# A change to a kernel

A Trainium2 kernel in raw Bass. Each change is traced through the code before it is run; then its result is given, and at the end why.

## The inputs

From the reference program:

~~~python
kernel_name = 'mk_prb_d1_jaxref_r4_6e888b'
~~~

The reference program's inputs, by name, type and shape:

~~~text
L0_attn_x: float32 [8, 1024, 256]
L0_attn_Wq: float32 [256, 256]
L0_attn_bq: float32 [256]
L0_attn_Wk: float32 [256, 256]
L0_attn_bk: float32 [256]
L0_attn_Wv: float32 [256, 256]
L0_attn_bv: float32 [256]
L0_attn_Wo: float32 [256, 256]
L0_attn_bo: float32 [256]
L0_ffn_Wg: float32 [256, 8]
L0_ffn_W1: float32 [8, 256, 352]
L0_ffn_W2: float32 [8, 256, 352]
L0_ffn_W3: float32 [8, 352, 256]
L0_ffn_Ws1: float32 [256, 704]
L0_ffn_Ws2: float32 [256, 704]
L0_ffn_Ws3: float32 [704, 256]
~~~

## The kernel

This version passes the check below. Parts that the changes do not touch are left out, as marked.

~~~python
from contextlib import ExitStack
import numpy as np
import concourse.bass as bass
from concourse import mybir
F32 = mybir.dt.float32
F32R = mybir.dt.float32r
I32 = mybir.dt.int32
ALU = mybir.AluOpType
ACT = mybir.ActivationFunctionType
AX = mybir.AxisListType
P = 128
NB, S, D = 8, 1024, 256
N = NB * S
NH, HD = 16, 16
NE, HE = 8, 352
HC = ((0, 128), (128, 128), (256, 96))
GT = 512
NG = N // GT
NT = N // P
BT = 256
NBLK = (2 * N - NE) // BT + NE
NSLOT = NBLK * BT
NCMP = N // BT
NPAIR = NB * NH // 2
NUP = 3 * NBLK
RAW = 4 * HE + 3 * D
W2_AT, W3_AT = 2 * HE, 4 * HE
PIECES = ((0, W2_AT), (W2_AT, W3_AT), (W3_AT, RAW))
SX = 2 * D
SHARED = (((0, SX), (SX, 2 * SX), (2 * SX, 3 * SX)), ((0, SX), (SX, 2 * SX), (2 * SX, 3 * SX)),
          ((0, 4 * P), (4 * P, 6 * P), (6 * P, 10 * P)))
SHARED_LOADS = (3, 3, 7)
SCALE = float(HD) ** -0.5
EPS = 1e-5
FIRST = 5
PAIR_AT = (2, 6, 11, 13)
V_AT = 10
NPAD = 8
UNITS = (1, 5), (1, 3, 5, 7), (1, 2, 3, 5, 6, 7), (1, 3)
MAX_BANKS = (2, 3, 7)
CUTS = (0, 352, 672, 2 * 512)
ORDER = "SuSuSuPSuSuSuPSuSuP"
FIRST_STEP = "SuSuSuLSuSuLSuSuLSu"
DOUBLE = (2, 6, 10, 14)
KMAX, KEXP = 52, 54
NPT = 8
SCAT_AT = 26
SEMS = (
    "c_ident c_bor c_wq c_wk c_wv c_w c_ali c_one c_pad c_r x0 x1 x2 x3 xn0 xn1 xn2 qh0 qh1 ql0 ql1 vs0 vs1 op0 op1 op2 op3 md0 md1 mx0 mx1 "
    "vst asd sdw asb ox0 ox1 zero wd xg0 xg1 sc0 sc1 wb0 wb1 wb2 xs0 xs1 xs2 xs3 yr0 yr1 xr0 xr1 oro ga0 ga1 ga2 ga3 res "
    "xt qkmm vmm mxmm smm pv obmm rtmm sct gmm up down sdn "
    "wsplh woh xh qkh vev exp acc1 rte rtc wsh sch sg hh yev och "
    "wspll bq wol ob st ag ve norm xl qkl mxred m16 mtr rcp rt rtw wslv scl hf hl ocl s1 gf fin "
    "nhalf rstd lgc pad vcp ones zmem mng mnh mnl nrm rg rtd rtm rtp rtb rts wslp xb ya"
).split()
class Turn:
    def __init__(self, e, sem):
        self.e, self.sem, self.seen = e, sem, {}
    def wait_ge(self, name, value):
        if value > self.seen.get(name, 0):
            self.seen[name] = value
            self.e.wait_ge(self.sem[name], value)
class Order:
    def run(self):
        self.begin()
        self.stats(0, 0)
        self.stats(0, 1)
        for half in range(2):
            self.norm(0, half)
        self.split_weights()
        self.columns(0)
        self.stats(1, 0)
        self.stats(1, 1)
        self.split_wo()
        self.pad(0)
        self.stats(2, 0)
        for half in range(2):
            self.norm(1, half)
        self.stats(2, 1)
        n = 0
        rows0 = 0
        for g in range(NG):
            if g + 3 < NG:
                self.stats(g + 3, 0)
            if g + 2 < NG:
                self.norm(g + 2, 0)
            if 0 < g and g + 1 < NG:
                self.columns(g + 1)
            self.pad(g + 1)
            if g == 0:
                self.ones_rows()
            for o in range(8 if g < NG - 1 else 5):
                if o < 4:
                    self.project_qk(g, o)
                else:
                    self.project_v(g, o - 4)
                if o == 4 and g == 0:
                    self.columns(1)
                if o == 7 and g == 0:
                    self.output_bias()
                if o == 1 and g + 2 < NG:
                    self.norm(g + 2, 1)
                if o == 3 and g + 3 < NG:
                    self.stats(g + 3, 1)
                if o == 3:
                    self.store_qk(g)
                if g >= FIRST and o in UNITS[max(g - NG + 4, 0)]:
                    for i in range(2):
                        self.max_unit(n, MAX_BANKS[n % 3])
                        n += 1
            if g < NG - 1:
                self.finish_v(g)
            if 0 <= g - V_AT < 2:
                self.load_v(0, g - V_AT)
                self.spread_v(0, g - V_AT)
            if rows0 == 1:
                self.place_rows(0)
            if rows0 or n >= 36:
                rows0 += 1
                if rows0 == 1:
                    self.max_rows(0)
            for r in range(4):
                if 0 <= g - PAIR_AT[r] < 2:
                    for i in range(2):
                        self.load_pair(r, 2 * (g - PAIR_AT[r]) + i)
        for s in range(8 * NPAIR):
            n = self.attention(s, n)
            if s % 8 == 0 and NPAIR - 5 <= s // 8 < NPAIR - 2:
                self.gather_weights(s // 8 - NPAIR + 5)
                self.load_slots(s // 8 - NPAIR + 5)
            if s == 8 * NPAIR - 8:
                self.load_slots(3)
            if s >= 8 * NPAIR - 8 and s % 8 in (2, 4, 6):
                self.split_block(0, s % 8 // 2 - 1)
        self.slot_columns(0)
        for s in range(8 * NPAIR, 8 * NPAIR + 2):
            n = self.attention(s, n)
        self.block_up(0, 0)
        self.split_block(1, 0)
        for b in range(NBLK):
            if b:
                self.block_up(b, 0)
            if b < NBLK - 1:
                self.slot_columns(b + 1)
            self.block_up(b, 1)
            if b == 0:
                self.heads(NPAIR - 1, 1)
            if b:
                self.block_down(b - 1)
            if b == NBLK - 1:
                self.group_columns(0)
            self.block_up(b, 2)
            if b + 3 <= NBLK + 2:
                self.gather_weights(b + 3)
            if b + 4 < NBLK:
                self.load_slots(b + 4)
            if b < 2:
                self.heads(NPAIR - 1, b + 2)
            if b == NBLK - 2:
                self.load_rows(0)
                self.load_rows(1)
                self.load_o(0)
                self.load_res(0)
        self.shared_up(0, 0)
        self.block_down(NBLK - 1)
        for x in (1, 2):
            for i in range(3):
                self.split_block(NBLK + x, i)
        for j in range(4):
            self.gather_rows(0, j)
        for g in range(NG + 1):
            if 0 < g < NG:
                self.shared_up(g, 0)
            if g >= 1:
                self.shared_down(g - 1)
            if g < NG:
                self.shared_up(g, 1)
                self.o_columns(g)
                self.shared_up(g, 2)
            if 1 <= g < NG:
                self.load_res(g)
                for j in range(4):
                    self.gather_rows(g, j)
            if g < NG:
                if g + 1 < NG:
                    self.load_o(g + 1)
                self.shared_up(g, 3)
                if g + 1 < NG:
                    self.group_columns(g + 1)
                self.shared_up(g, 4)
                self.shared_up(g, 5)
                if g + 2 < NG:
                    self.load_rows(g + 2)
        self.end()
    def attention(self, s, n):
        r, kc = divmod(s, 8)
        if s % 2 == 0:
            i = v = last = 0
            for c in FIRST_STEP if s == 0 else ORDER:
                if c == "L":
                    last += 1
                    self.project_v(NG - 1, last)
                elif c == "S":
                    if r < NPAIR:
                        self.scores(r, kc + i // 4, i // 2 % 2, i % 2)
                    i += 1
                elif c == "u":
                    if n < 32 * NPAIR:
                        self.max_unit(n)
                        n += 1
                else:
                    if v == 0 and kc == 4 and r + 1 < NPAIR:
                        self.max_rows(r + 1)
                    if s >= 2:
                        self.values(*divmod(s - 2, 8), v)
                    v += 1
            if s == 0:
                self.finish_v(NG - 1)
                self.begin_heads()
            if kc == 0:
                self.next_pair(r)
            elif kc == 6 and r + 1 < NPAIR:
                self.place_rows(r + 1)
            if kc >= 4 and r >= 1:
                self.heads(r - 1, kc // 2 - 1)
        if r % 2 == 0 and r // 2 < NE and kc == 1:
            self.pack_expert(r // 2)
        if s % 2 and s // 2 < NBLK:
            self.clear_slots(s // 2, 32 * r + 4 * kc)
        g, half = divmod(r - SCAT_AT, 2)
        if 0 <= g < NG and kc % 2:
            self.scatter_rows(g, 4 * half + kc // 2, 32 * r + 4 * kc)
        if kc == 3 and half == 0 and 0 <= g + 1 < NG:
            self.load_group(g + 1)
        if r % 8 in (3, 5) and r < NPAIR - 8:
            if kc == 1:
                self.load_v(r // 8 + 1, r % 8 // 4)
            elif kc == 7:
                self.spread_v(r // 8 + 1, r % 8 // 4)
        if s % 4 == 3:
            self.route(s // 4)
        return n
    def next_pair(self, r):
        if r >= 1:
            self.heads(r - 1, 0)
        for i in range(4):
            if 1 <= r and r + 3 < NPAIR:
                self.load_pair(r + 3, i)
        if r >= 2:
            self.heads(r - 2, 3)
    def begin(self): pass
    def stats(self, g, half): pass
    def split_weights(self): pass
    def norm(self, g, half): pass
    def columns(self, g): pass
    def split_wo(self): pass
    def pad(self, i): pass
    def ones_rows(self): pass
    def project_qk(self, g, o): pass
    def project_v(self, g, j): pass
    def output_bias(self): pass
    def store_qk(self, g): pass
    def finish_v(self, g): pass
    def max_unit(self, n, bank=None): pass
    def max_rows(self, r): pass
    def place_rows(self, r): pass
    def load_v(self, b, f): pass
    def spread_v(self, b, f): pass
    def load_pair(self, r, i): pass
    def begin_heads(self): pass
    def scores(self, r, kc, hh, half): pass
    def values(self, r, kc, v): pass
    def heads(self, r, i): pass
    def pack_expert(self, e): pass
    def clear_slots(self, b, n): pass
    def load_group(self, g): pass
    def scatter_rows(self, g, i, n): pass
    def route(self, i): pass
    def gather_weights(self, b): pass
    def load_slots(self, b): pass
    def split_block(self, b, i): pass
    def slot_columns(self, b): pass
    def block_up(self, b, hc): pass
    def block_down(self, b): pass
    def group_columns(self, g): pass
    def load_rows(self, g): pass
    def load_o(self, g): pass
    def load_res(self, g): pass
    def shared_up(self, g, j): pass
    def shared_down(self, g): pass
    def gather_rows(self, g, j): pass
    def o_columns(self, g): pass
    def end(self): pass
class Ring(Order):
    def __init__(self):
        self.turns = []
        self.run()
    def max_unit(self, n, bank=None):
        if bank is None:
            self.turns.append(("max", n))
    def route(self, i):
        if i == 15:
            self.turns += [("count", 0), ("count", 1)]
    def bank(self, what, i):
        return 4 + self.turns.index((what, i)) % 4
def rows(w):
    return w.rearrange("(c p) n -> p c n", p=P)
def unit(n):
    r, u = divmod(n, 32)
    if r < 2:
        return r, 1 - u % 2, u // 4, u // 2 % 2
    return r, 1 - u // 2 % 2, u // 4, u % 2
def up_index(g, j):
    return NUP + 6 * g + j
def pieces(b):
    return PIECES if b < NBLK else SHARED[b - NBLK]
def loads(b):
    return 16 * (b // 3 + 1) if b < NBLK else 16 * (b // 3 + SHARED_LOADS[b - NBLK])
def build(nc, t, out):
    ctx = ExitStack()
    with ctx:
        sem = {n: ctx.enter_context(nc.semaphore("s_" + n)) for n in SEMS}
        def sbuf(stack, name, shape, dt=F32):
            return stack.enter_context(nc.sbuf_tensor(name, shape, dt))
        def dram(name, shape):
            return nc.dram_tensor(name, shape, F32).ap()
        ps = ctx.enter_context(nc.psum_tensor("ps", [P, 8, 512], F32))
# ... lines 328 to 360 left out
        OPS = sbuf(ctx, "OPS", [P, 12 * S], F32R)
        QO = OPS[:, 0:4 * S].rearrange("p (k n) -> p k n", k=4)
        KO = OPS[:, 4 * S:8 * S].rearrange("p (k n) -> p k n", k=4)
        VB = sbuf(ctx, "VB", [P, 8 * S])
        vb = VB[:, :].rearrange("p (b c n) -> p b c n", b=2, c=8)
        A = ExitStack()
# ... lines 367 to 371 left out
        xt = sbuf(A, "xt", [P, 4, 4, D])
        stats = sbuf(A, "stats", [P, 2, 4, 6])
        mv = sbuf(A, "mv", [P, 2, 4, 2])
        veps = sbuf(A, "veps", [P, 2, 4])
        rstd = sbuf(A, "rstd", [P, 2, 4])
        xn = sbuf(A, "xn", [P, 3, 4, D])
        XH, XL = (sbuf(A, n, [P, 2, 2, GT], F32R) for n in ("XH", "XL"))
# ... lines 379 to 384 left out
        B = ExitStack()
# ... lines 386 to 406 left out
        C = ExitStack()
        OH, OL = (sbuf(C, n, [P, 2, GT], F32R) for n in ("OH", "OL"))
        sbuf(C, "sparec", [P, 2048])
        WR = [sbuf(C, f"WR{i}c", [P, RAW]) for i in range(3)]
        WB = [sbuf(C, "WB0c", [P, 2 * RAW], F32R)]
# ... lines 412 to 414 left out
        CH = OPS[:, 8192:10240].rearrange("p (b c n) -> p b c n", b=2, c=2)
        CL = OPS[:, 10240:12288].rearrange("p (b c n) -> p b c n", b=2, c=2)
        HH = OPS[:, 0:4096].rearrange("p (s n) -> p s n", s=8)
        HL = OPS[:, 4096:8192].rearrange("p (s n) -> p s n", s=8)
# ... lines 419 to 426 left out
        def pt(n):
            s = n % NPT
            return pta[:, s, :] if s < NPT // 2 else ptb[:, s - NPT // 2, :]
        def xslot(b):
            return xr[:, b // 2 % 2, 2 * (b % 2):2 * (b % 2) + 2, :]
        def over_tiles(a):
            return a.rearrange("p (u e) -> p u e", u=1).broadcast_to([P, NT, NE])
        def over_experts(a):
            return a.rearrange("p (n u) -> p n u", u=1).broadcast_to([P, NT, NE])
        def projections_over(w):
            w.wait_ge("lgc", NG)
            w.wait_ge("vmm", 4 * NG)
            w.wait_ge("wol", 1)
            for k in range(2):
                w.wait_ge(f"qh{k}", 16 * NG // 2)
                w.wait_ge(f"ql{k}", 16 * NG // 2)
                w.wait_ge(f"vs{k}", 16 * NG // 2)
            for k in range(3):
                w.wait_ge(f"xn{k}", 16 * len(range(k, NG, 3)))
        def attention_over(w):
            for k in range(2):
                w.wait_ge(f"ox{k}", 16 * NPAIR // 2)
            w.wait_ge("acc1", NPAIR)
            w.wait_ge("vcp", 2 * NB)
        class Tensor(Order):
            def __init__(self, e):
                self.e, self.w = e, Turn(e, sem)
            def mm(self, o, l, r, start, stop):
                return self.e.matmul(o, l, r, start=start, stop=stop)
            def mm3(self, o, ks, start=True, stop=True):
                n = 3 * len(ks)
                i = 0
                for lh, ll, rh, rl in ks:
                    for l, r in ((ll, rh), (lh, rl), (lh, rh)):
                        last = self.mm(o, l, r, start and i == 0, stop and i == n - 1)
                        i += 1
                return last
            def turn(self, o, in_):
                return self.e.transpose(o, in_, ident[:, :])
            def columns(self, g):
                w = self.w
                w.wait_ge("c_ident", 16)
                w.wait_ge("norm", 2 * g + 2)
                w.wait_ge("xh", g)
                w.wait_ge("xl", g)
                for c in range(2):
                    for j in range(4):
                        last = self.turn(ps[:, c, j * P:(j + 1) * P], xn[:, g % 3, j, c * P:(c + 1) * P])
                last.then_inc(sem["xt"], 1)
            def project_bank(self, i):
                g, o = divmod(i - 3, 8)
                if i >= 3 and o < 4:
                    self.w.wait_ge("qkh", 4 * g + o + 1)
                    self.w.wait_ge("qkl", 4 * g + o + 1)
                elif i >= 3:
                    self.w.wait_ge("vev", 4 * g + o - 3)
                return 4 + i % 3
            def project_qk(self, g, o):
                k, c0 = g % 2, (o % 2) * P
                self.w.wait_ge("xh", g + 1)
                self.w.wait_ge("xl", g + 1)
                self.w.wait_ge("wspll", 3)
                bank = self.project_bank(8 * g + o)
                self.mm3(ps[:, bank, :], [(Wqk["h"][:, o // 2, c, c0:c0 + P], Wqk["l"][:, o // 2, c, c0:c0 + P],
                                           XH[:, k, c, :], XL[:, k, c, :]) for c in range(2)]).then_inc(sem["qkmm"], 1)
            def project_v(self, g, j):
                k = g % 2
                if g < NG - 1 or j == 0:
                    bank = self.project_bank(8 * g + 4 + j)
                else:
                    bank = 3
                    self.w.wait_ge("mxred", ring.turns[0][1])
                    self.w.wait_ge("vev", 4 * g + j)
                self.mm3(ps[:, bank, 0:D + NE], [(XH[:, k, c, j * P:(j + 1) * P], XL[:, k, c, j * P:(j + 1) * P],
                                                  Wv["h"][:, c, :], Wv["l"][:, c, :])
                                                 for c in range(2)]).then_inc(sem["vmm"], 1)
            def output_bias(self):
                self.w.wait_ge("c_w", 64)
                for c in range(2):
                    q = self.mm(ps[:, 3, 0:D], bvc[:, c:c + 1].broadcast_to([P, P]), Wost[:, c, :], c == 0, c == 1)
                q.then_inc(sem["obmm"], 1)
# ... lines 508 to 522 left out
            def max_unit(self, n, bank=None):
                r, hh, i, half = unit(n)
                k, h0 = r % 4, 64 * hh
                self.w.wait_ge(f"op{k}", 256 * (r // 4 + 1))
                if bank is None:
                    bank = self.ring_bank("max", n)
                else:
                    self.w.wait_ge("mxred", n - 2)
                self.mm(ps[:, bank, :], QO[h0:h0 + KMAX, k, i * P:(i + 1) * P],
                        KO[h0:h0 + KMAX, k, half * GT:(half + 1) * GT], True, True).then_inc(sem["mxmm"], 1)
            def scores(self, r, kc, hh, half):
                k, h0, n = r % 4, 64 * hh, 32 * r + 4 * kc + 2 * hh + half
                self.w.wait_ge(f"op{k}", 256 * (r // 4 + 1))
                self.w.wait_ge(f"mx{r % 2}", 32 * (r // 2 + 1))
                if n < 3:
                    self.w.wait_ge("xh", NG)
                    self.w.wait_ge("xl", NG)
                if n == 2:
                    self.w.wait_ge("mxred", ring.turns[0][1])
                self.w.wait_ge("exp", n - 2)
                self.mm(ps[:, n % 3, :], KO[h0:h0 + KEXP, k, kc * P:(kc + 1) * P],
                        QO[h0:h0 + KEXP, k, half * GT:(half + 1) * GT], True, True).then_inc(sem["smm"], 1)
            def values(self, r, kc, v):
                b, j = divmod(r, NH // 2)
                for c in range(kc, kc + 2):
# ... lines 548 to 556 left out
                    for hh in range(2):
                        for half in range(2):
                            g4 = 2 * hh + half
                            done = self.mm(ps[32 * g4:32 * g4 + 32, 3, at],
                                           vb[:, b % 2, c, 32 * (2 * j + hh):32 * (2 * j + hh) + 32],
                                           pt(n + hh)[:, half * GT:(half + 1) * GT][:, at], c == 0 and v == 0,
                                           c == 7 and v == 2)
                    if at.stop == GT:
                        done.then_inc(sem["pv"], 1)
            def route(self, i):
                if i != 15:
                    return
                flat = rt["eq"][:, :, :].rearrange("p n e -> p (n e)")
                self.w.wait_ge("rtm", 1)
                self.w.wait_ge("c_r", 32)
                self.w.wait_ge("ones", 1)
                b0 = self.ring_bank("count", 0)
                self.mm(ps[:, b0, :], tri[:, :], flat, True, True)
                b1 = self.ring_bank("count", 1)
                self.mm(ps[:, b1, :], onesm[:, :], flat, True, True).then_inc(sem["rtmm"], 1)
            def slot_columns(self, b):
                k = b % 2
                self.w.wait_ge(f"xs{b % 4}", 16 * (b // 4 + 1))
                if b < 2:
                    self.w.wait_ge("exp", 32 * NPAIR)
                self.w.wait_ge("sch", b - 1)
                self.w.wait_ge("scl", b - 1)
                for c in range(2):
                    for j in range(2):
                        q = self.turn(ps[:, k, (2 * c + j) * P:(2 * c + j + 1) * P], xslot(b)[:, j, c * P:(c + 1) * P])
                q.then_inc(sem["sct"], 1)
            def operands(self, xh, xl, wt, at, hn):
                return [(wt[:, at + c * HE:at + c * HE + hn], wt[:, RAW + at + c * HE:RAW + at + c * HE + hn],
                         xh[:, c, :], xl[:, c, :]) for c in range(2)]
# ... lines 591 to 622 left out
            def group_columns(self, g):
                b = NBLK + g
                self.w.wait_ge(f"xr{b % 2}", 16 * (g // 2 + 1))
                self.w.wait_ge("sch", b)
                self.w.wait_ge("scl", b)
                self.w.wait_ge("och", g)
                self.w.wait_ge("ocl", g)
                for c in range(2):
                    for j in range(4):
                        q = self.turn(ps[:, c, j * P:(j + 1) * P], xr[:, b % 2, j, c * P:(c + 1) * P])
                q.then_inc(sem["sct"], 1)
# ... lines 634 to 654 left out
            def shared_operands(self, xh, xl, wt, at, step):
                return [(wt[:, at + c * step:at + c * step + P], wt[:, RAW + at + c * step:RAW + at + c * step + P],
                         xh[:, c, :], xl[:, c, :]) for c in range(2)]
# ... lines 658 to 684 left out
        class Scalar(Order):
            def __init__(self, e):
                self.e, self.w = e, Turn(e, sem)
            def begin(self):
                e = self.e
                e.dma_start(Wst[:, 0, :, :], rows(t["Wq"])).then_inc(sem["c_wq"], 16)
                e.dma_start(Wst[:, 1, :, :], rows(t["Wk"])).then_inc(sem["c_wk"], 16)
                e.dma_start(Wvst[:, :, 0:D], rows(t["Wv"])).then_inc(sem["c_wv"], 16)
                e.dma_start(Wvst[:, :, D:D + NE], rows(t["Wg"])).then_inc(sem["c_wv"], 16)
            def split_weights(self):
                e = self.e
                self.w.wait_ge("c_wq", 16)
                e.activation(Wqk["h"][:, 0, :, :], Wst[:, 0, :, :], ACT.Copy, scale=SCALE).then_inc(sem["wsplh"], 1)
                self.w.wait_ge("c_wk", 16)
                e.copy(Wqk["h"][:, 1, :, :], Wst[:, 1, :, :]).then_inc(sem["wsplh"], 1)
                self.w.wait_ge("c_wv", 32)
                e.copy(Wv["h"][:, :, :], Wvst[:, :, :]).then_inc(sem["wsplh"], 1)
            def split_wo(self):
                self.w.wait_ge("c_w", 64)
                self.e.copy(WoH[:, :, :], Wost).then_inc(sem["woh"], 1)
            def columns(self, g):
                self.w.wait_ge("vmm", 4 * (g - 1))
                self.w.wait_ge("xt", g + 1)
                self.e.copy(XH[:, g % 2, :, :], ps[:, 0:2, :]).then_inc(sem["xh"], 1)
            def project_qk(self, g, o):
                k, bank = g % 2, 4 + (8 * g + o) % 3
                self.w.wait_ge("bq", 1)
                self.w.wait_ge("wol", 1)
                self.w.wait_ge(f"qh{k}", 16 * (g // 2))
                self.w.wait_ge(f"ql{k}", 16 * (g // 2))
                self.w.wait_ge("qkmm", 4 * g + o + 1)
                self.e.activation(qkH[:, k, o, :], ps[:, bank, :], ACT.Identity,
                                  bias=bqk[:, o:o + 1]).then_inc(sem["qkh"], 1)
            def project_v(self, g, j):
                k, bank = g % 2, 4 + (8 * g + 4 + j) % 3 if g < NG - 1 or j == 0 else 3
                self.w.wait_ge(f"vs{k}", 16 * (g // 2))
                self.w.wait_ge("lgc", g - 1)
                if g == 1:
                    self.w.wait_ge("obmm", 1)
                self.w.wait_ge("vmm", 4 * g + j + 1)
                self.e.copy(vs[:, k, j, :], ps[:, bank, 0:D + NE]).then_inc(sem["vev"], 1)
            def scores(self, r, kc, hh, half):
                m, n = 16 * r + 2 * kc + hh, 32 * r + 4 * kc + 2 * hh + half
                if m % NPT >= NPT // 2:
                    for k in range(2):
                        self.w.wait_ge(f"qh{k}", 16 * NG // 2)
                        self.w.wait_ge(f"ql{k}", 16 * NG // 2)
                self.w.wait_ge("pv", m // 2 - 3)
                self.w.wait_ge("smm", n + 1)
                self.e.activation(pt(m)[:, half * GT:(half + 1) * GT], ps[:, n % 3, :], ACT.Exp).then_inc(sem["exp"], 1)
            def values(self, r, kc, v):
                if kc == 6 and v == 2:
                    projections_over(self.w)
                    self.w.wait_ge(f"ox{r % 2}", 16 * (r // 2))
                    self.w.wait_ge("pv", 8 * (r + 1))
                    self.e.copy(accs[:, r % 2, :], ps[:, 3, :]).then_inc(sem["acc1"], 1)
            def route(self, i):
                if i == 11:
                    self.w.wait_ge("rtd", 1)
                    self.e.activation(rs["s"][:, :], rs["s"][:, :], ACT.Exp).then_inc(sem["rte"], 1)
                elif i == 15:
                    self.w.wait_ge("rtmm", 1)
                    for j, counts in enumerate((rt["rk"], rt["pa"])):
                        self.e.copy(counts[:, :, :].rearrange("p n e -> p (n e)"), ps[:, ring.bank("count", j), :]
                                    ).then_inc(sem["rtc"], 1)
            def split_block(self, b, i):
                if b > NBLK + 2:
                    return
                lo, hi = pieces(b)[i]
                self.w.wait_ge(f"wb{b % 3}", loads(b))
                self.w.wait_ge("down", b - 2)
                if b in (1, 2):
                    self.w.wait_ge("acc1", NPAIR)
                    self.w.wait_ge("zero", 16 * NBLK)
                    self.w.wait_ge("wd", 80 * NE)
                self.e.copy(WB[b % 3][:, lo:hi], WR[b % 3][:, lo:hi]).then_inc(sem["wsh"], 1)
            def slot_columns(self, b):
                k = b % 2
                self.w.wait_ge("up", 3 * (b - 1))
                self.w.wait_ge("sct", b + 1)
                self.e.copy(CH[:, k, :, 0:BT], ps[:, k, :].rearrange("p (c n) -> p c n", c=2)).then_inc(sem["sch"], 1)
            def block_up(self, b, hc):
                hn, n = HC[hc][1], 3 * b + hc
                s, k, bank = n % 8, n % 4, 2 + n % 4
                self.w.wait_ge("hf", n - 3)
                self.w.wait_ge("up", n + 1)
                self.e.activation(sgq[0:hn, k, :], ps[0:hn, bank, 0:BT], ACT.Silu).then_inc(sem["sg"], 1)
                if b or hc:
                    self.split_block(b + 1, hc)
                self.w.wait_ge("down", (n - 8) // 3 + 1)
                self.w.wait_ge("hf", n + 1)
                self.e.copy(HH[0:hn, s, 0:BT], hfq[0:hn, k, :]).then_inc(sem["hh"], 1)
            def block_down(self, b):
                k, bank = b % 2, 6 + b % 2
                self.w.wait_ge(f"yr{k}", 16 * (b // 2))
                self.w.wait_ge("down", b + 1)
                self.e.copy(yr[:, k, 0:2, :].rearrange("p j d -> p (j d)"), ps[:, bank, :]).then_inc(sem["yev"], 1)
            def group_columns(self, g):
                b = NBLK + g
                self.w.wait_ge("up", NUP + 6 * (g - 1) if g > 1 else 3 * (b - 1))
                self.w.wait_ge("sct", b + 1)
                self.e.copy(CH[:, b % 2, :, :], ps[:, 0:2, :]).then_inc(sem["sch"], 1)
            def o_columns(self, g):
                self.w.wait_ge("sdn", 4 * g)
                self.w.wait_ge("oro", 32 * (g + 1))
                self.e.copy(OH[:, :, :], orow[:, :, :]).then_inc(sem["och"], 1)
# ... lines 791 to 809 left out
        class Vector(Order):
            def __init__(self, e):
                self.e, self.w = e, Turn(e, sem)
            def stats(self, g, half):
                e, k = self.e, g % 2
                self.w.wait_ge(f"x{g % 4}", 16 * (g // 4 + 1))
                for j in (2 * half, 2 * half + 1):
                    q = e.bn_stats(stats[:, k, j, :], xt[:, g % 4, j, :])
                q.then_inc(sem["st"], 1)
                if half:
                    self.w.wait_ge("st", 2 * g + 2)
                    for j in range(4):
                        q = e.bn_aggr(mv[:, k, j, :], stats[:, k, j, :])
                    q.then_inc(sem["ag"], 1)
                    self.w.wait_ge("ag", g + 1)
                    e.tensor_scalar(veps[:, k, :], mv[:, k, :, 1], EPS, None, ALU.add).then_inc(sem["ve"], 1)
            def split_weights(self):
                e = self.e
                self.w.wait_ge("wsplh", 1)
                e.scalar_tensor_tensor(Wqk["l"][:, 0, :, :], Wst[:, 0, :, :], SCALE, Wqk["h"][:, 0, :, :].bitcast(F32),
                                       ALU.mult, ALU.subtract).then_inc(sem["wspll"], 1)
                self.w.wait_ge("wsplh", 2)
                e.tensor_tensor(Wqk["l"][:, 1, :, :], Wst[:, 1, :, :], Wqk["h"][:, 1, :, :].bitcast(F32),
                                ALU.subtract).then_inc(sem["wspll"], 1)
                self.w.wait_ge("wsplh", 3)
                e.tensor_tensor(Wv["l"][:, :, :], Wvst[:, :, :], Wv["h"][:, :, :].bitcast(F32),
                                ALU.subtract).then_inc(sem["wspll"], 1)
            def split_wo(self):
                e = self.e
                self.w.wait_ge("c_w", 64)
                e.tensor_scalar(bqk[:, 0:2], bqk[:, 0:2], SCALE, None, ALU.mult).then_inc(sem["bq"], 1)
                self.w.wait_ge("woh", 1)
                e.tensor_tensor(WoL[:, :, :], Wost, WoH[:, :, :].bitcast(F32), ALU.subtract).then_inc(sem["wol"], 1)
            def output_bias(self):
                self.w.wait_ge("c_bor", 16)
                self.w.wait_ge("obmm", 1)
                self.e.tensor_tensor(bor[:, :], ps[:, 3, 0:D], bor[:, :], ALU.add).then_inc(sem["ob"], 1)
            def norm(self, g, half):
                k, n = g % 2, g % 3
                self.w.wait_ge("rstd", g + 1)
                self.w.wait_ge("xt", g - 2)
                self.w.wait_ge(f"xn{n}", 16 * (g // 3))
                for j in (2 * half, 2 * half + 1):
                    q = self.e.tensor_scalar(xn[:, n, j, :], xt[:, g % 4, j, :], mv[:, k, j, 0:1],
                                             rstd[:, k, j:j + 1], ALU.subtract, ALU.mult)
                q.then_inc(sem["norm"], 1)
            def columns(self, g):
                k = g % 2
                self.w.wait_ge("vmm", 4 * (g - 1))
                self.w.wait_ge("xh", g + 1)
                self.e.tensor_tensor(XL[:, k, :, :], ps[:, 0:2, :], XH[:, k, :, :].bitcast(F32),
                                     ALU.subtract).then_inc(sem["xl"], 1)
            def project_qk(self, g, o):
                k, bank = g % 2, 4 + (8 * g + o) % 3
                self.w.wait_ge("bq", 1)
                self.w.wait_ge(f"ql{k}", 16 * (g // 2))
                self.w.wait_ge("qkh", 4 * g + o + 1)
                self.e.scalar_tensor_tensor(qkL[:, k, o, :], ps[:, bank, :], bqk[:, o:o + 1],
                                            qkH[:, k, o, :].bitcast(F32), ALU.add, ALU.subtract
                                            ).then_inc(sem["qkl"], 1)
            def max_unit(self, n, bank=None):
                u = n % 32
                r, hh, i, half = unit(n)
                bank = ring.bank("max", n) if bank is None else bank
                if u // 2 not in DOUBLE or r < 2:
                    self.w.wait_ge("mxmm", n + 1)
                    self.e.reduce_max(mx[:, r % 2, hh, i, half:half + 1], ps[:, bank, :], AX.X).then_inc(sem["mxred"], 1)
                elif half:
                    self.w.wait_ge("mxmm", n + 1)
                    self.e.reduce_max(mx[:, r % 2, hh, i, :], ps[:, bank - 1:bank + 1, :], AX.X).then_inc(sem["mxred"], 2)
                if u == 0 and r:
                    self.fold(r - 1)
                elif n == 32 * NPAIR - 1:
                    self.fold(r)
            def fold(self, r):
                self.w.wait_ge("mxred", 32 * (r + 1))
                self.w.wait_ge("mnl", r - 1)
                self.e.tensor_reduce(m16[:, r % 2, :, :], mx[:, r % 2, :, :, :], AX.X, ALU.max).then_inc(sem["m16"], 1)
            def max_rows(self, r):
                self.w.wait_ge("mnl", r + 1)
                self.w.wait_ge(f"md{r % 2}", 16 * (r // 2))
                self.e.transpose(mT[:, r % 2, :], mneg[:, r % 2, :, :, :].rearrange("p h l i -> p (h l i)")
                                 ).then_inc(sem["mtr"], 1)
# ... lines 893 to 964 left out
            def split_block(self, b, i):
# ... lines 966 to 969 left out
                self.w.wait_ge("wsh", 3 * b + i + 1)
                if b == NBLK + 2 and i == 2:
                    hi = 8 * P
                    self.e.tensor_tensor(wt[64:P, RAW + hi:RAW + hi + D], WR[b % 3][64:P, hi:hi + D],
# ... lines 974 to 977 left out
            def slot_columns(self, b):
                k = b % 2
                self.w.wait_ge("up", 3 * (b - 1))
                self.w.wait_ge("sch", b + 1)
                self.e.tensor_tensor(CL[:, k, :, 0:BT], ps[:, k, :].rearrange("p (c n) -> p c n", c=2),
                                     CH[:, k, :, 0:BT].bitcast(F32), ALU.subtract).then_inc(sem["scl"], 1)
# ... lines 984 to 997 left out
            def group_columns(self, g):
                b = NBLK + g
                self.w.wait_ge("up", NUP + 6 * (g - 1) if g > 1 else 3 * (b - 1))
                self.w.wait_ge("sch", b + 1)
                self.e.tensor_tensor(CL[:, b % 2, :, :], ps[:, 0:2, :], CH[:, b % 2, :, :].bitcast(F32),
                                     ALU.subtract).then_inc(sem["scl"], 1)
            def o_columns(self, g):
                self.w.wait_ge("sdn", 4 * g)
                self.w.wait_ge("och", g + 1)
                self.e.tensor_tensor(OL[:, :, :], orow[:, :, :], OH[:, :, :].bitcast(F32),
                                     ALU.subtract).then_inc(sem["ocl"], 1)
# ... lines 1009 to 1045 left out
            def second(self, g, j):
                i, k = 4 * g + j, g % 2
                self.w.wait_ge("s1", i + 1)
                self.e.scalar_tensor_tensor(yr[:, k, j, :], gath[:, j, 1, :], prob[:, 1, i:i + 1], yr[:, k, j, :],
                                            ALU.mult, ALU.add).then_inc(sem["gf"], 1)
        class Pool(Order):
            def __init__(self, e):
                self.e, self.w = e, Turn(e, sem)
            def begin(self):
                self.e.memset(nhalf[:, :], -0.5).then_inc(sem["nhalf"], 1)
                self.e.dma_start(Oned[:, :], t["c_one"]).then_inc(sem["c_one"], 16)
                self.e.dma_start(Alid[:, :, :, :], t["c_alibi"]).then_inc(sem["c_ali"], 16)
            def ones_rows(self):
                self.w.wait_ge("c_one", 16)
                for i in range(2):
                    self.e.dma_start(QO[64 * i + 48:64 * i + 50, :, :].bitcast(F32).rearrange("l k n -> l (k n)"),
                                     Oned[0:2, :]).then_inc(sem["c_pad"], 16)
                    self.e.dma_start(KO[64 * i + 50:64 * i + 54, :, :].bitcast(F32).rearrange("l k n -> l (k n)"),
                                     Oned[0:4, :]).then_inc(sem["c_pad"], 16)
            def stats(self, g, half):
                if half:
                    k = g % 2
                    self.w.wait_ge("nhalf", 1)
                    self.w.wait_ge("ve", g + 1)
                    self.e.tensor_tensor(rstd[:, k, :], veps[:, k, :], nhalf[:, :], ALU.pow).then_inc(sem["rstd"], 1)
            def pad(self, i):
                if i >= NPAD:
                    return
                self.w.wait_ge("rstd", min(i + 2, NG))
                self.e.memset(vb.rearrange("p b c (h d) -> p (b c) h d", d=32)[:, 2 * i:2 * i + 2, :, HD:32], 1.0
                              ).then_inc(sem["pad"], 1)
            def finish_v(self, g):
                e, k = self.e, g % 2
                self.w.wait_ge("vev", 4 * g + 4)
                e.tensor_copy(Lg[:, 4 * g:4 * g + 4, :], vs[:, k, :, D:D + NE]).then_inc(sem["lgc"], 1)
            def load_v(self, b, f):
                i = 2 * b + f
                self.w.wait_ge("vcp", i)
                self.w.wait_ge(f"vs{f}", 16 * (b + 1))
                self.e.dma_start(vst[:, :, :], v_rows[b, f]).then_inc(sem["vst"], 16)
            def spread_v(self, b, f):
                i = 2 * b + f
                self.w.wait_ge("pad", NPAD)
                self.w.wait_ge("pv", 64 * (b - 1))
                self.w.wait_ge("vst", 16 * (i + 1))
                self.e.tensor_copy(vb[:, b % 2, 4 * f:4 * f + 4, :].rearrange("p c (h d) -> p c h d", d=32)[:, :, :, 0:HD],
                                   vst[:, :, :].rearrange("p c (h d) -> p c h d", d=HD)).then_inc(sem["vcp"], 1)
            def begin_heads(self):
                e = self.e
                projections_over(self.w)
                e.dma_start(tri[:, :], t["c_tri"]).then_inc(sem["c_r"], 16)
                e.dma_start(crow[:, :], t["c_row"]).then_inc(sem["c_r"], 16)
                e.memset(onesm[:, :], 1.0).then_inc(sem["ones"], 1)
                e.memset(mone[:, :], -1.0).then_inc(sem["ones"], 1)
                e.memset(zero[:, :], 0.0).then_inc(sem["zmem"], 1)
            def max_unit(self, n, bank=None):
                e = self.e
                r, u = divmod(n, 32)
                k2 = r % 2
                if u == 31:
                    self.w.wait_ge("m16", r + 1)
                    e.tensor_scalar(m16[:, k2, :, :], m16[:, k2, :, :], -1.0, None, ALU.mult).then_inc(sem["mng"], 1)
                    self.w.wait_ge("mtr", r - 1)
                    self.w.wait_ge("mng", r + 1)
                    e.tensor_copy(mneg[:, k2, :, 0, :].bitcast(F32R), m16[:, k2, :, :]).then_inc(sem["mnh"], 1)
                    self.w.wait_ge("mnh", r + 1)
                    e.tensor_tensor(mneg[:, k2, :, 1, :], m16[:, k2, :, :], mneg[:, k2, :, 0, :], ALU.subtract
                                    ).then_inc(sem["mnl"], 1)
            def heads(self, r, i):
                if i == 1:
                    self.w.wait_ge("ones", 2)
                    self.w.wait_ge("asd", 16 * (r + 1))
                    self.e.tensor_tensor(sq[:, :], sq[:, :], mone[:, :], ALU.pow).then_inc(sem["rcp"], 1)
                if i != 3:
                    return
                self.w.wait_ge("asb", 16 * (r + 1))
                self.e.tensor_tensor(accs[:, r % 2, :], accs[:, r % 2, :], asum[:, :], ALU.mult
                                     ).then_inc(sem["nrm"], 1)
            def pack_expert(self, x):
                e = self.e
                w1, w2, w3 = t["W1"][x], t["W2"][x], t["W3"][x]
                d = Wd[x * P:(x + 1) * P, :]
                e.dma_start(d[:, 0:W2_AT].rearrange("p (c n) -> p c n", c=2), rows(w1)).then_inc(sem["wd"], 16)
                e.dma_start(d[:, W2_AT:W3_AT].rearrange("p (c n) -> p c n", c=2), rows(w2)).then_inc(sem["wd"], 16)
                e.dma_start(d[:, W3_AT:W3_AT + 2 * D].rearrange("p (c n) -> p c n", c=2), rows(w3[0:2 * P, :])
                            ).then_inc(sem["wd"], 16)
                e.dma_start(d[0:96, W3_AT + 2 * D:RAW], w3[2 * P:HE, :]).then_inc(sem["wd"], 16)
                self.w.wait_ge("zmem", 1)
                e.dma_start(d[96:P, W3_AT + 2 * D:RAW], zero[0:32, :]).then_inc(sem["wd"], 16)
# ... lines 1135 to 1186 left out
            def add_shifted(self, level, n, a, b, done):
                e, sh = self.e, 1 << level
                if level % 2:
                    a, b = b, a
                self.w.wait_ge("rg", done + 2 * level)
                e.tensor_copy(b[:, 0:sh], a[:, 0:sh]).then_inc(sem["rg"], 1)
                e.tensor_tensor(b[:, sh:n], a[:, sh:n], a[:, 0:n - sh], ALU.add).then_inc(sem["rg"], 1)
            def clear_slots(self, b, n):
                self.w.wait_ge("zmem", 1)
                if n > 0:
                    self.w.wait_ge("smm", n)
                self.e.dma_start(Xs[b * BT:(b + 1) * BT, :].rearrange("(p j) d -> p j d", p=P),
                                 zero[:, :].rearrange("p (u d) -> p u d", u=1).broadcast_to([P, 2, D])
                                 ).then_inc(sem["zero"], 16)
            def load_group(self, g):
                k = g % 2
                self.w.wait_ge(f"sc{k}", 128 * (g // 2))
                self.e.dma_start(xr[:, k, :, :], xn_v[g]).then_inc(sem[f"xg{k}"], 16)
            def scatter_rows(self, g, i, n):
                e, k = self.e, g % 2
                self.w.wait_ge("rts", 2)
                self.w.wait_ge("zero", 16 * NBLK)
                self.w.wait_ge(f"xg{k}", 16 * (g // 2 + 1))
                self.w.wait_ge("smm", n)
                j, c = divmod(i, 2)
                e.indirect_dma_start(
                    Xs[:, :], bass.IndirectOffsetOnAxis(ap=slot[:, c, 4 * g + j:4 * g + j + 1], axis=0),
                    xr[:, k, j, :], None).then_inc(sem[f"sc{k}"], 16)
# ... lines 1215 to 1243 left out
            def split_block(self, b, i):
                if b > NBLK + 2 or i != 0:
                    return
                lo, hi = pieces(b)[0]
                wt = WB[b % 3]
                self.w.wait_ge("wsh", 3 * b + 1)
                self.e.tensor_tensor(wt[:, RAW + lo:RAW + hi], WR[b % 3][:, lo:hi], wt[:, lo:hi].bitcast(F32),
                                     ALU.subtract).then_inc(sem["wslp"], 1)
            def block_up(self, b, hc):
                if b or hc:
                    self.split_block(b + 1, hc)
            def gather_rows(self, g, j):
                i = 4 * g + j
                self.w.wait_ge("yr0", 16 * ((NBLK + 1) // 2))
                self.w.wait_ge("yr1", 16 * (NBLK // 2))
                self.w.wait_ge("rtp", 1)
                self.w.wait_ge("gf", i - 3)
                if i == 0:
                    attention_over(self.w)
                for c in range(2):
                    self.e.indirect_dma_start(gath[:, j, c, :], None, Ys[:, :],
                                              bass.IndirectOffsetOnAxis(ap=slot[:, c, i:i + 1], axis=0)
                                              ).then_inc(sem[f"ga{j}"], 16)
            def shared_down(self, g):
                e, k = self.e, g % 2
                self.w.wait_ge("ob", 1)
                self.w.wait_ge("res", 16 * (g + 1))
                self.w.wait_ge("hl", up_index(g + 1, 0))
                e.tensor_tensor(xres, xres, bor[:, :].rearrange("p (u d) -> p u d", u=1).broadcast_to([P, 4, D]),
                                ALU.add).then_inc(sem["xb"], 1)
                if g < NG - 1:
                    self.w.wait_ge("gf", 4 * g + 4)
                    self.w.wait_ge("xb", g + 1)
                    e.tensor_tensor(yr[:, k, :, :], yr[:, k, :, :], xres, ALU.add).then_inc(sem["ya"], 1)
        class Sync(Order):
            def __init__(self, e):
                self.e, self.w = e, Turn(e, sem)
            def load_x(self, g):
                self.w.wait_ge("norm", 2 * (g - 3))
                self.e.dma_start(xt[:, g % 4, :, :], x_v[g]).then_inc(sem[f"x{g % 4}"], 16)
            def begin(self):
# ... lines 1285 to 1297 left out
                e.dma_start(bor[:, :], t["bo"].rearrange("(a n) -> a n", a=1).broadcast_to([P, D])
                            ).then_inc(sem["c_bor"], 16)
            def norm(self, g, half):
                if half:
                    self.w.wait_ge("norm", 2 * g + 2)
                    self.e.dma_start(xn_v[g], xn[:, g % 3, :, :]).then_inc(sem[f"xn{g % 3}"], 16)
                    if g + 4 < NG:
                        self.load_x(g + 4)
            def store_qk(self, g):
                k = g % 2
                self.w.wait_ge("qkh", 4 * g + 4)
                self.e.dma_start(QKh[g], qkH[:, k, :, :].bitcast(F32)).then_inc(sem[f"qh{k}"], 16)
                self.w.wait_ge("qkl", 4 * g + 4)
                self.e.dma_start(QKl[g], qkL[:, k, :, :].bitcast(F32)).then_inc(sem[f"ql{k}"], 16)
            def finish_v(self, g):
                k = g % 2
                self.w.wait_ge("vev", 4 * g + 4)
                self.e.dma_start(v_v[g], vs[:, k, :, 0:D]).then_inc(sem[f"vs{k}"], 16)
# ... lines 1316 to 1338 left out
            def max_rows(self, r):
                self.w.wait_ge("mtr", r + 1)
                self.w.wait_ge(f"mx{r % 2}", 32 * (r // 2))
                self.e.dma_start(Md[r % 2].rearrange("(c b n) -> b c n", c=32, b=4), mT[:, r % 2, :]
                                 ).then_inc(sem[f"md{r % 2}"], 16)
            def place_rows(self, r):
                self.w.wait_ge(f"md{r % 2}", 16 * (r // 2 + 1))
                for hh in range(2):
                    self.e.dma_start(QO[64 * hh + 52:64 * hh + 54, r % 4, :].bitcast(F32),
                                     Md[r % 2, 16 * P * hh:16 * P * (hh + 1)].rearrange("(l n) -> l n", l=2)
                                     ).then_inc(sem[f"mx{r % 2}"], 16)
# ... lines 1350 to 1368 left out
            def load_slots(self, b):
                self.w.wait_ge("zero", 16 * NBLK)
                for k in range(2):
                    self.w.wait_ge(f"sc{k}", 64 * NG)
                self.w.wait_ge("sct", b - 3)
                self.e.dma_start(xslot(b), xs_v[b]).then_inc(sem[f"xs{b % 4}"], 16)
            def block_down(self, b):
                k = b % 2
                self.w.wait_ge("yev", b + 1)
                self.e.dma_start(ys_v[b], yr[:, k, 0:2, :]).then_inc(sem[f"yr{k}"], 16)
            def load_rows(self, g):
                k = (NBLK + g) % 2
                self.w.wait_ge("sct", NBLK + g - 1 if g >= 2 else NBLK)
                self.e.dma_start(xr[:, k, :, :], xn_v[g]).then_inc(sem[f"xr{k}"], 16)
            def load_o(self, g):
                attention_over(self.w)
                self.w.wait_ge("och", g)
                self.w.wait_ge("ocl", g)
                for c in range(2):
                    self.e.dma_start(orow[:, c, :], otd_v[g // 2, c, g % 2, :, 0:HD, :]).then_inc(sem["oro"], 16)
            def load_res(self, g):
                self.w.wait_ge("acc1", NPAIR)
                self.w.wait_ge("ya", g)
                self.e.dma_start(xres, x_v[g]).then_inc(sem["res"], 16)
            def shared_down(self, g):
                k = g % 2
                if g < NG - 1:
                    self.w.wait_ge("ya", g + 1)
                    self.e.dma_start(out_v[g], yr[:, k, :, :]).then_inc(sem[f"yr{k}"], 16)
                else:
                    for j in range(4):
                        self.w.wait_ge("fin", j + 1)
                        self.e.dma_start(out_v[g][:, j, :], yr[:, k, j, :]).then_inc(sem[f"yr{k}"], 16)
            def end(self):
                self.w.wait_ge("yr0", 16 * ((NBLK + 1) // 2 + NG // 2))
                self.w.wait_ge("yr1", 16 * (NBLK // 2 + NG // 2 + 3))
        block = ctx.enter_context(nc.Block())
        @block.tensor
        def _(e):
            Tensor(e).run()
        @block.vector
        def _(e):
            Vector(e).run()
        @block.scalar
        def _(e):
            Scalar(e).run()
        @block.gpsimd
        def _(e):
            Pool(e).run()
        @block.sync
        def _(e):
            Sync(e).run()
def constants():
    slopes = (1.0 / 2.0 ** (np.arange(NH, dtype=np.float32) / NH)).astype(np.float32)
    k = np.arange(S, dtype=np.float32).reshape(S // GT, P, GT // P).swapaxes(1, 2).reshape(S) - (S - 1)
    alibi = np.stack([slopes[:, None] * k[None, :], slopes[:, None] * -k[None, :]]).astype(np.float32)
    first = (alibi.view(np.uint32) & np.uint32(0xFFFFF000)).view(np.float32)
    alibi = np.stack([first, alibi - first], axis=2)
    tri = np.triu(np.ones((P, P), np.float32), 1)
    row = np.concatenate([8.0 - np.arange(8), float(BT) * np.arange(NCMP), np.arange(NBLK), [0.0]]).astype(np.float32)
    row = np.tile(row[None, :], (P, 1))
    row[:, -1] = np.arange(P)
    return {"c_ident": np.eye(P, dtype=np.float32), "c_one": np.ones((4, 4 * S), np.float32), "c_alibi": alibi, "c_tri": tri, "c_row": row}
_NAMES = {"L0_attn_x": "x", "L0_attn_Wq": "Wq", "L0_attn_bq": "bq", "L0_attn_Wk": "Wk", "L0_attn_bk": "bk",
# ... lines 1433 to 1435 left out
def kernel(**inputs):
# ... lines 1437 to 1442 left out
    for short, a in named.items():
        arrays[f"in_{short}"] = a
        t[short] = nc.dram_tensor(f"in_{short}", a.shape, mybir.dt.from_np(a.dtype), kind="ExternalInput").ap()
    out = nc.dram_tensor("out_0", (NB, S, D), F32, kind="ExternalOutput").ap()
# ... lines 1447 to 1450 left out
~~~

## The check

Each version is built for the chip and then run in the instruction-level simulator with its race detector on. The run must end, and the outputs must be finite and agree with the reference within bounds. A version can fail by a data race, a semaphore race, a deadlock, NaN or inf, wrong values, a read of memory that it has not written, or a refusal by the build. The simulator fills memory that was never written with NaN and refuses most reads of bytes that still belong to an earlier tile.

## Change 1, to the kernel above

~~~diff
--- before.py
+++ after.py
@@ -73,16 +73,14 @@
         self.stats(1, 1)
         self.split_wo()
         self.pad(0)
-        self.stats(2, 0)
         for half in range(2):
             self.norm(1, half)
-        self.stats(2, 1)
         n = 0
         rows0 = 0
         for g in range(NG):
-            if g + 3 < NG:
+            if 0 < g and g + 3 < NG:
                 self.stats(g + 3, 0)
-            if g + 2 < NG:
+            if 0 < g and g + 2 < NG:
                 self.norm(g + 2, 0)
             if 0 < g and g + 1 < NG:
                 self.columns(g + 1)
@@ -98,9 +96,14 @@
                     self.columns(1)
                 if o == 7 and g == 0:
                     self.output_bias()
-                if o == 1 and g + 2 < NG:
+                if g == 0 and o in (1, 2):
+                    self.stats(2, o - 1)
+                if g == 0 and o in (5, 6):
+                    self.stats(3, o - 5)
+                    self.norm(2, o - 5)
+                if o == 1 and 0 < g and g + 2 < NG:
                     self.norm(g + 2, 1)
-                if o == 3 and g + 3 < NG:
+                if o == 3 and 0 < g and g + 3 < NG:
                     self.stats(g + 3, 1)
                 if o == 3:
                     self.store_qk(g)
~~~

### Trace

1. The hunks in order.
- Hunk 1a removes `self.stats(2, 0)` and `self.stats(2, 1)` from before the loop. These touch `xt[:, 2]`, `stats`/`mv`/`veps`/`rstd` half k=0, and semaphores `st`, `ag`, `ve`, `rstd`.
- Hunk 1b guards `stats(g + 3, 0)` and `norm(g + 2, 0)` at the top of the loop with `0 < g`, so at g=0 neither `stats(3, 0)` nor `norm(2, 0)` is called there. These touch `xt[:, 3]`, `xn[:, 2]`, `norm`.
- Hunk 2a adds, at g=0, `stats(2, o - 1)` for o=1,2.
- Hunk 2b adds, at g=0, `stats(3, o - 5)` and `norm(2, o - 5)` for o=5,6.
- Hunk 2c guards `norm(g + 2, 1)` at o=1 with `0 < g`.
- Hunk 2d guards `stats(g + 3, 1)` at o=3 with `0 < g`.
- No pool, shape, bank or dtype changes. All five engines walk the same `Order.run`, so the call order of each engine moves together.

2. Constants: N = 8*1024 = 8192, GT = 512, so NG = 16. NPAD = 8. The number of calls is unchanged: `stats(2,*)`, `stats(3,*)` and `norm(2,*)` are each still called once for each half, and the guarded forms serve g>=1 as before (g=1 gives `stats(4,0)` and `norm(3,0)`). The counts of `st`, `ag`, `ve`, `rstd` and `norm` over the whole run therefore stay the same; only positions move.

3. Vector, new order: `stats(0,*)`, `norm(0,*)`, weights, `columns(0)`, `stats(1,*)`, `split_wo`, `norm(1,*)`. Then at g=0: the `project_qk` evacuations with `stats(2,0)` after o=1 and `stats(2,1)` after o=2; o=3; o=4 with `columns(1)`; o=5 with `stats(3,0)`, `norm(2,0)`; o=6 with `stats(3,1)`, `norm(2,1)`.
- Are the counts in `stats` still right? `self.w.wait_ge("st", 2 * g + 2)` for g=2 asks 6, and six increments have been issued by `stats(0..2)` in that order. For g=3 it asks 8, met by the same counting. These close.

4. Is the shared k=0 half of `mv` overwritten too early? `stats(2,1)` writes `mv[:, 0]`, which `norm(0)` reads; `norm(0)` is earlier on the same queue, as before, and the wait for `st` >= 6 ahead of `bn_aggr` covers it. `stats(3,*)` writes `mv[:, 1]`, read by `norm(1)`, again earlier and covered by the wait for `st` >= 8. `norm(2,0)` at o=5 reads `mv[:, 0]`, and the next writer of that half is `stats(4,1)` at g=1. No new overlap on that engine.
- `norm(2, 0)` waits on `self.w.wait_ge("rstd", g + 1)`, which is 3. Who brings `rstd` to 3?

5. The only printed producer is Pool `stats`: under `if half`, `self.e.tensor_tensor(rstd[:, k, :], veps[:, k, :], nhalf[:, :], ALU.pow).then_inc(sem["rstd"], 1)`. One increment comes from each `stats(g, 1)`, so `stats(2, 1)` makes it 3. In the new order that call sits at g=0, o=2.

6. Pool, walked by hand from the start:
- `begin`: memset and two DMAs.
- `stats(0,1)`: waits `nhalf` 1 and `ve` 1; `rstd` becomes 1.
- `stats(1,1)`: waits `ve` 2; `rstd` becomes 2.
- `pad(0)`: `self.w.wait_ge("rstd", min(i + 2, NG))` = min(2, 16) = 2. Met by the two earlier Pool instructions.
- The old order had `stats(2,1)` next, making `rstd` 3. It is now gone from here.
- g=0, top: `stats(3,0)` would do nothing on Pool anyway, because half is 0. Then `self.pad(g + 1)`, which is `pad(1)`.
- `pad(1)`: i=1 is below NPAD=8, so there is no early return. The wait is for `rstd` >= min(3, 16) = 3.

7. Can that wait be met? `rstd` holds 2 at most. The third increment belongs to Pool's own `stats(2,1)`, placed later in Pool's stream, at o=2 of the same g=0 trip. `self.pad(g + 1)` stands above the `for o in range(...)` loop, and the wait stands in Pool's own instruction stream ahead of that instruction.
- Does `Turn` drop the wait? `if value > self.seen.get(name, 0)` compares 3 with the 2 seen in `pad(0)`, so the wait is issued.
- The Trainium skill states that the GpSimd queue is strict FIFO, and each engine has its own instruction stream, so nothing later on Pool can overtake a blocked wait.
- Pool therefore waits for an increment that only a later Pool instruction makes. It is a self-cycle, independent of timing.

8. Could another engine raise `rstd`? In the printed methods, Vector only waits on it, in `norm`, and neither Sync nor Scalar mentions it in printed code. The left-out Pool parts come after `pack_expert` and later; those names are attention or expert work, reached after the loop. No printed line supplies the increment.

9. The consequence on the other engines. Pool never reaches `ones_rows`, `stats(2,1)` or `finish_v(0)`. Vector proceeds through `project_qk(0, 0..3)`, `columns(1)` and `stats(3,0)` as far as its data allow, then stops in `norm(2, 0)` at `rstd` >= 3. Sync waits for `norm` >= 6 in `norm(2,1)`, and Tensor stops later at `columns(2)`, which needs `norm` 6. The final waits in Sync `end` are never met.

10. Remaining places, briefly. The Sync load of `x` for group 6 moves later with `norm(2, 1)`: `load_x` waits `norm` >= 2*(6-3) = 6, which is that same call's count, so it would be consistent.
- On Vector at o=6, `stats(3,1)` precedes `norm(2,1)`; it increments `ve` to 4, which Pool `stats(3,1)` needs. There is no reverse dependency there.
- In later trips `pad(2)` at g=1 asks for `rstd` 4, and `stats(3,1)` at g=0, o=6 stands before it on Pool. Only `pad(1)` has its producer after it.
- No wait was removed, and no new race was found before the stop: everything before `pad(1)` on Pool is as it was, and the moved Vector work still carries its waits.

11. Weighing. The self-wait on Pool in `pad(1)` is certain on every schedule, and no earlier fault was found in the moved calls. The forecast is a hang: Pool blocks for ever at `rstd` >= 3, and Vector, Sync and Tensor block behind it.

Verdict before the run: it deadlocks (chance of passing: 2 in 100).

### Result

The version deadlocked.

~~~text
DeadlockException: Deadlock detected!
simulate(): machine quiescent with 22 timeline(s) still parked — deadlock:
  core 0 I-136: parked on SemWait { wait: SyncWait { sync_type: semaphore, id: 195, ant_name: Some("s_norm"), wait_mode: sem_ge_imm, wait_value: Some(6), wait_reg: None }, receive_overhead_ns: 12 }
  core 0 I-22057: parked on SemWait { wait: SyncWait { sync_type: semaphore, id: 213, ant_name: Some("s_rstd"), wait_mode: sem_ge_imm, wait_value: Some(3), wait_reg: None }, receive_overhead_ns: 7 }
  core 0 I-29011: parked on SemWait { wait: SyncWait { sync_type: semaphore, id: 160, ant_name: Some("s_xt"), wait_mode: sem_ge_imm, wait_value: Some(3), wait_reg: None }, receive_overhead_ns: 8 }
[cut]
~~~

## Trying a fix

Step 7 found it: `s_rstd` at 3 is the count of `pad(1)` and of Vector's `norm(2, 0)`; the cut message does not say which owns I-22057. `s_norm` 6 and `s_xt` 3 follow. `pad(1)` needs its producer first; moving it keeps the postponed statistics.

~~~diff
--- before.py
+++ after.py
@@ -85,5 +85,6 @@
             if 0 < g and g + 1 < NG:
                 self.columns(g + 1)
-            self.pad(g + 1)
+            if 0 < g:
+                self.pad(g + 1)
             if g == 0:
                 self.ones_rows()
@@ -99,4 +100,6 @@
                 if g == 0 and o in (1, 2):
                     self.stats(2, o - 1)
+                    if o == 2:
+                        self.pad(1)
                 if g == 0 and o in (5, 6):
                     self.stats(3, o - 5)
~~~

Pool now issues `stats(2, 1)` before `pad(1)`, so `rstd` reaches 3 once Vector raises `ve` to 3. `pad(2)` needs 4, already issued by `stats(3, 1)` in the previous trip. The eight `pad` calls, all waits and the space totals stay. The new risk is a later fault that the stop hid; the moved `norm` and `stats` calls keep their counts and buffer turns, so a pass is likely. Chance of passing: 91 in 100.

The patched version passed the check.

The pass confirms the cause: with `pad(1)` behind `stats(2, 1)` in Pool's order, the run ends and the outputs agree; the patched version was not run on a chip. The patch cures the fault, and both hunks are parts of one move. It keeps every postponed call and wait of the change, and gives up only the place of the `pad(1)` memset ahead of `ones_rows`. The printed `pad` calls show no second place to mend.

## Why change 1 failed

The deciding rule comes from the code, with the Trainium skill's statement that each engine runs its own instruction stream: a wait that stands ahead of the only instruction able to satisfy it, in the same stream, can never be met. In the original kernel `self.stats(2, 1)` stood before the loop, which protected the unchanged `pad` line. A chip would hang too (not run).

The trace in hindsight. The forecast was right. Steps 5 to 7 decided it, and they hold when recounted. Step 10's remark that `pad(1)` alone has its producer after it also holds: `pad(i)` for i from 2 to 7 asks i + 2, and `stats(i + 1, 1)` runs in the trip before.

Step 8 rested in part on left-out lines. The deadlock agrees that nothing unseen raised `rstd` to 3. In step 10 the clause that everything before `pad(1)` on Pool is as it was is false: `stats(2, 1)` stood there in the old order and is gone, as step 6 notes. The forecast does not rest on that clause.

The trace named no second fault, and the patched version's pass showed none.

To carry over. When calls are moved in an issue order that every engine walks, check on each engine that the moved call still precedes, in that engine's stream, any wait that cannot be met without its increments, including waits in methods the diff does not touch, as `pad` here.
